# A change to a kernel

A Trainium2 kernel in Tile for eight cores. Each change is traced through the code before it is run; then its result is given, and at the end why.

## The inputs

From the reference program:

~~~python
kernel_name = 'mk_recurrent_d1_jaxref_r8_281d79'
~~~

The reference program's inputs, by name, type and shape, before any split over the cores:

~~~text
L0_attn_x: bfloat16 [16, 256, 128]
L0_attn_Wq: bfloat16 [128, 128]
L0_attn_Aq: bfloat16 [128, 8]
L0_attn_Bq: bfloat16 [8, 128]
L0_attn_Wk: bfloat16 [128, 128]
L0_attn_Ak: bfloat16 [128, 8]
L0_attn_Bk: bfloat16 [8, 128]
L0_attn_Wv: bfloat16 [128, 128]
L0_attn_Av: bfloat16 [128, 8]
L0_attn_Bv: bfloat16 [8, 128]
L0_attn_Wp: bfloat16 [128, 128]
L0_ffn_W1: bfloat16 [8, 128, 512]
L0_ffn_b1: bfloat16 [8, 512]
L0_ffn_W2: bfloat16 [8, 512, 128]
L0_ffn_b2: bfloat16 [8, 128]
L0_ffn_Wr: bfloat16 [128, 8]
L0_ffn_br: bfloat16 [8]
~~~

## The kernel

This version passes the check below.

~~~python
import numpy as np
import ml_dtypes
import concourse.bass as bass
import concourse.tile as tile
from concourse import mybir
from concourse.libnrt import PhysicalAddress, get_dma_mask_from_physical, logical_to_physical_core_id
BF = mybir.dt.bfloat16
F16 = mybir.dt.float16
F32 = mybir.dt.float32
ACTF = mybir.ActivationFunctionType
OP = mybir.AluOpType
AX = mybir.AxisListType
NEG = -1.0e30
MROW = 11
MSC = 64.0
def input_shard_spec():
    return {"L0_attn_x": (("core_a", "core_b", "hbm"), None, None)}
def _bc(ap, axis, n):
    shape = list(ap.shape)
    shape[axis] = n
    return ap.broadcast_to(shape)
def _consts():
    ident = np.eye(128)
    k = np.arange(32)[:, None]
    c = np.arange(32)[None, :]
    u = np.arange(224)[None, :]
    tri1 = np.where((c > k) | (k == 31), NEG, 0.0)
    win1 = np.where(k == 31, u < 96, (u - 96 == k)).astype(np.float64)
    tri2 = np.where((k > c) | (k == 0), NEG, 0.0)
    win2 = np.where(k == 0, u >= 128, (u - 96 == k)).astype(np.float64)
    mc = np.tile(np.concatenate([tri1, tri2, win1, win2], axis=1), (4, 1))
    jt = np.zeros((128, 256))
    for p in range(128):
        if p % 32 in (8, 9, 10):
            jt[p] = np.arange(256)
        if p % 32 == MROW:
            jt[p] = MSC
    start = 2.0 ** (-(2.0 ** (-(4 - 3))))
    slopes = [np.float32(start * start**i) for i in range(16)]
    al = np.zeros((128, 4), np.float32)
    for g in range(4):
        for r in range(4):
            s = np.float32(slopes[4 * g + r])
            for k in range(3):
                part = np.float32(s.astype(ml_dtypes.bfloat16))
                al[32 * r + 8 + k, g] = -part
                s = np.float32(s - part)
    rank = np.tile(8.0 - np.arange(8), (128, 1))
    return (
        np.concatenate([ident, al, rank], axis=1).astype(ml_dtypes.bfloat16),
        np.concatenate([jt, mc], axis=1).astype(ml_dtypes.bfloat16),
    )
def kernel(tc, ins, outs):
    nc = tc.nc
    x_d = ins["L0_attn_x"]
    out = outs[0]
    ca_np, cb_np = _consts()
    ca_d = nc.inline_tensor(ca_np, name="ca")
    cb_d = nc.inline_tensor(cb_np, name="cb")
    with (
        tc.sbuf_pool(name="s", bufs=1) as s,
        tc.sbuf_pool(name="w", bufs=2) as w,
        tc.psum_pool(name="pa", bufs=2) as pa,
        tc.psum_pool(name="pf", bufs=2) as pf,
        tc.psum_pool(name="py", bufs=1) as py,
        tc.psum_pool(name="pm", bufs=1) as pm,
    ):
        x = s.tile([128, 2, 2, 128], BF, name="x")
        ca = s.tile([128, 140], BF, name="ca")
        cb = s.tile([128, 768], BF, name="cb")
        la = s.tile([128, 3, 32], BF, name="la")
        lb = s.tile([128, 128], BF, name="lb")
        wqkv = s.tile([128, 3, 128], BF, name="wqkv")
        wp = s.tile([128, 128], BF, name="wp")
        wr = s.tile([128, 8], BF, name="wr")
        br = s.tile([128, 8], BF, name="br")
        b1 = s.tile([8, 512], BF, name="b1")
        b2 = s.tile([8, 128], BF, name="b2")
        w1 = s.tile([128, 8, 512], BF, name="w1")
        w2 = s.tile([128, 8, 4, 128], BF, name="w2")
        nc.vector.memset(la[:], 0.0)
        nc.sync.dma_start(out=x[:], in_=x_d[:, :, :].rearrange("b (p c) d -> p b c d", c=2))
        nc.scalar.dma_start(out=ca[:], in_=ca_d[:, :])
        for i, n in enumerate("qkv"):
            (nc.sync, nc.sync, nc.scalar)[i].dma_start(out=la[:, i, 0:8], in_=ins["L0_attn_A" + n][:, :])
            nc.gpsimd.dma_start(out=lb[32 * i : 32 * i + 8, :], in_=ins["L0_attn_B" + n][:, :])
        for i, n in enumerate("qkv"):
            (nc.scalar, nc.sync, nc.sync)[i].dma_start(out=wqkv[:, i], in_=ins["L0_attn_W" + n][:, :])
        nc.sync.dma_start(out=wr[:], in_=ins["L0_ffn_Wr"][:, :])
        nc.sync.dma_start(out=cb[:], in_=cb_d[:, :])
        nc.gpsimd.dma_start(out=br[:], in_=_bc(ins["L0_ffn_br"][:].unsqueeze(0), 0, 128))
        nc.sync.dma_start(out=b1[:], in_=ins["L0_ffn_b1"][:, :])
        nc.sync.dma_start(out=wp[:], in_=ins["L0_attn_Wp"][:, :])
        for h in range(2):
            es = slice(4 * h, 4 * h + 4)
            nc.sync.dma_start(out=w1[:, es], in_=ins["L0_ffn_W1"][es].rearrange("e d h -> d e h"))
            nc.sync.dma_start(out=w2[:, es], in_=ins["L0_ffn_W2"][es].rearrange("e (p c) d -> p e c d", c=4))
        nc.sync.dma_start(out=b2[:], in_=ins["L0_ffn_b2"][:, :])
        ident = ca[:, 0:128]
        alb = ca[:, 128:132]
        rank = ca[:, 132:140]
        jt = cb[:, 0:256]
        tri = cb[:, 256:320].rearrange("p (m c) -> p m c", m=2)
        win = cb[:, 320:768].rearrange("p (m u) -> p m u", m=2)
        tiny = s.tile([128, 4], F32, name="tiny")
        mhalf = s.tile([128, 4], F32, name="mhalf")
        wz = s.tile([128, 512], BF, name="wz")
        every = [s.tile([128, 7, 256], BF, name=f"every{b}") for b in range(2)]
        nc.vector.memset(tiny[:], 1.0)
        nc.vector.memset(wz[:], 0.0)
        tiny3 = s.tile([128, 4], F32, name="tiny3")
        nc.scalar.activation(tiny3[:], tiny[:], ACTF.Exp)
        nc.gpsimd.memset(mhalf[:], -0.5)
        psel = s.tile([128, 16, 32], BF, name="psel")
        nc.vector.memset(psel[:], 0.0)
        nc.vector.memset(every[0][:], 0.0)
        nc.vector.memset(every[1][:, 3:7], 0.0)
        nc.gpsimd.memset(every[1][:, 0:3], 0.0)
        ones = s.tile([128, 128], BF, name="ones")
        nc.gpsimd.memset(ones[:], 1.0)
        nc.gpsimd.tensor_copy(psel[:, :, 0:8], ident.rearrange("p (h d) -> p h d", d=8))
        psel = psel[:].rearrange("p h d -> p (h d)")
        nm = [s.tile([128, 128], BF, name=f"nm{i}") for i in range(2)]
        for i in range(2):
            nc.gpsimd.memset(nm[i][:], 0.0)
        v1 = s.tile([128, 4, 16, 9], F16, name="v1")
        pz = py.tile([128, 512], F32, name="pz", tag="y")
        for _ in range(7):
            nc.tensor.matmul(pz[:], wz[:, 0:128], wz[:], start=True, stop=True)
        al = s.tile([128, 4], F32, name="al")
        st = s.tile([128, 4, 6], F32, name="st")
        mv = s.tile([128, 4, 2], F32, name="mv")
        ve = s.tile([128, 4], F32, name="ve")
        rstd = s.tile([128, 4], F32, name="rstd")
        nmr = s.tile([128, 1], F32, name="nmr")
        xn = s.tile([128, 4, 128], F16, name="xn")
        xc = x[:].rearrange("p b c d -> p (b c) d")
        aT = s.tile([96, 128], BF, name="aT")
        xT = s.tile([128, 4, 128], BF, name="xT")
        we = s.tile([128, 3, 128], F16, name="we")
        wqT = s.tile([128, 512], F16, name="wqT")
        wkT = s.tile([128, 512], F16, name="wkT")
        wvT = s.tile([128, 128], F16, name="wvT")
        xnT = s.tile([128, 2, 256], F16, name="xnT")
        xnT2 = xnT[:].rearrange("d b t -> d (b t)")
        wpT = s.tile([128, 128], BF, name="wpT")
        lg = s.tile([128, 5, 8], F32, name="lg")
        lgc = s.tile([128, 4, 8], F32, name="lgc")
        lmx = s.tile([128, 4], F32, name="lmx")
        eqm = s.tile([128, 4, 8], F32, name="eqm")
        idx = s.tile([128, 4], BF, name="idx")
        idxb = s.tile([128, 2, 256], BF, name="idxb")
        b1T = s.tile([128, 4, 8], F32, name="b1T")
        qT = [s.tile([128, 2, 256], F16, name=f"qT{g}") for g in range(4)]
        kT = [s.tile([128, 2, 256], F16, name=f"kT{g}") for g in range(4)]
        with tc.manual_schedule(
            engines={mybir.EngineType.PE, mybir.EngineType.DVE, mybir.EngineType.Activation, mybir.EngineType.Pool}
        ):
            for c in range(4):
                nc.vector.bn_stats(st[:, c], xc[:, c])
            for c in range(4):
                nc.vector.bn_aggr(mv[:, c], st[:, c])
            nc.vector.tensor_scalar(ve[:], mv[:, :, 1], 1e-5, None, OP.add)
            nc.gpsimd.tensor_tensor(rstd[:], ve[:], mhalf[:], OP.pow)
            nc.vector.tensor_copy(al[:], alb)
            paT = pf.tile([96, 128], BF, name="paT", tag="f")
            nc.tensor.transpose(paT[:], la[:].rearrange("p n r -> p (n r)"), ident)
            nc.scalar.activation(aT[:], paT[:], ACTF.Copy, scale=2.0)
            pt = pf.tile([128, 4, 128], BF, name="pt", tag="f")
            for c in range(4):
                nc.tensor.transpose(pt[:, c], xc[:, c], ident)
            nc.scalar.copy(xT[:], pt[:])
            pab = pa.tile([128, 2, 512], F32, name="pab", tag="a")
            pav = pm.tile([128, 128], F32, name="pav", tag="m")
            for i in range(3):
                dst = pab[:, i, 0:128] if i < 2 else pav[:]
                nc.tensor.matmul(dst, aT[32 * i : 32 * i + 8, :], lb[32 * i : 32 * i + 8, :], start=True, stop=True)
            nc.vector.tensor_tensor(we[:, 0:2], pab[:, :, 0:128], wqkv[:, 0:2], OP.add)
            pwq = pf.tile([128, 512], F32, name="pwq", tag="f")
            nc.tensor.matmul(pwq[:], we[:, 0], psel, start=True, stop=True)
            pwk = pf.tile([128, 512], F32, name="pwk", tag="f")
            nc.tensor.matmul(pwk[:], we[:, 1], psel, start=True, stop=True)
            prl = pa.tile([128, 2, 512], F32, name="prl", tag="a")
            rl = prl[:, 0, 0:40].rearrange("p (n e) -> p n e", e=8)
            for c in range(4):
                nc.tensor.matmul(rl[:, c], xT[:, c], wr[:], start=True, stop=True)
            nc.tensor.matmul(rl[:, 4], ones[:], wr[:], start=True, stop=True)
            nc.vector.scalar_tensor_tensor(nmr[:], mv[:, 3:4, 0], -1.0, rstd[:, 3:4], OP.mult, OP.mult)
            nc.scalar.activation(xn[:, 3], xc[:, 3], ACTF.Identity, bias=nmr[:], scale=rstd[:, 3:4])
            for c in range(3):
                nc.vector.tensor_scalar(xn[:, c], xc[:, c], mv[:, c, 0:1], rstd[:, c : c + 1], OP.subtract, OP.mult)
            nc.vector.tensor_tensor(we[:, 2], pav[:], wqkv[:, 2], OP.add)
            ptn0 = py.tile([128, 2, 128], F32, name="ptn0", tag="y")
            ptn1 = pm.tile([128, 2, 128], F32, name="ptn1", tag="m")
            for c in range(2):
                nc.tensor.matmul(ptn0[:, c], xn[:, c], ident, start=True, stop=True)
            nc.tensor.matmul(ptn1[:, 1], xn[:, 3], ident, start=True, stop=True)
            nc.tensor.matmul(ptn1[:, 0], xn[:, 2], ident, start=True, stop=True)
            nc.scalar.activation(wqT[:], pwq[:], ACTF.Copy, scale=1.0 / np.sqrt(8.0))
            nc.vector.tensor_copy(wkT[:], pwk[:])
            nc.scalar.copy(xnT[:, 0].rearrange("d (p c) -> d p c", c=2), ptn0[:].rearrange("d c p -> d p c"))
            nc.vector.tensor_copy(xnT[:, 1].rearrange("d (p c) -> d p c", c=2), ptn1[:].rearrange("d c p -> d p c"))
            nc.scalar.copy(lg[:], rl)
            nc.gpsimd.tensor_tensor(lgc[:], _bc(mv[:, :, 0:1], 2, 8), _bc(lg[:, 4:5], 1, 4), OP.mult)
            nc.gpsimd.tensor_tensor(lgc[:], lg[:, 0:4], lgc[:], OP.subtract)
            nc.gpsimd.tensor_tensor(lgc[:], lgc[:], _bc(rstd[:].unsqueeze(2), 2, 8), OP.mult)
            nc.gpsimd.tensor_tensor(lgc[:], lgc[:], _bc(br[:].unsqueeze(1), 1, 4), OP.add)
            nc.gpsimd.memset(v1[:], 1.0)
            def qk(g):
                pool, tag = ((pf, "f"), (pf, "f")) if g % 2 == 0 else ((py, "y"), (pm, "m")), None
                (p0, t0), (p1, t1) = pool
                pq = p0.tile([128, 512], F32, name="pq", tag=t0)
                pk = p1.tile([128, 512], F32, name="pk", tag=t1)
                nc.tensor.matmul(pq[:], wqT[:, g * 128 : g * 128 + 128], xnT2, start=True, stop=True)
                nc.tensor.matmul(pk[:], wkT[:, g * 128 : g * 128 + 128], xnT2, start=True, stop=True)
                nc.scalar.activation(
                    qT[g][:].rearrange("p b t -> p (b t)"), pq[:], ACTF.Identity, bias=al[:, g : g + 1]
                )
                nc.vector.tensor_tensor(
                    kT[g][:], pk[:].rearrange("p (b t) -> p b t", b=2), _bc(jt.unsqueeze(1), 1, 2), OP.add
                )
            qk(0)
            nc.vector.tensor_reduce(lmx[:], lgc[:], axis=AX.X, op=OP.max)
            nc.vector.tensor_tensor(eqm[:], lgc[:], _bc(lmx[:].unsqueeze(2), 2, 8), OP.is_equal)
            nc.gpsimd.tensor_tensor(eqm[:], eqm[:], _bc(rank.unsqueeze(1), 1, 4), OP.mult)
            qk(1)
            nc.vector.tensor_reduce(idx[:], eqm[:], axis=AX.X, op=OP.max)
            pwv = pa.tile([128, 2, 512], F32, name="pwv", tag="a")
            nc.tensor.matmul(pwv[:, 0, 0:128], we[:, 2], ident, start=True, stop=True)
            b1v = b1[:].rearrange("e (p c) -> e p c", c=4)
            for c in range(4):
                nc.tensor.matmul(pwv[:, 1, 8 * c : 8 * c + 8], b1v[:, :, c], ident[0:8, 0:8], start=True, stop=True)
            pwp = pwv[:, 1, 64:128].bitcast(BF)
            nc.tensor.transpose(pwp, wp[:], ident)
            nc.scalar.activation(wpT[:], pwp, ACTF.Copy, scale=0.5)
            nc.scalar.copy(wvT[:], pwv[:, 0, 0:128])
            nc.scalar.copy(b1T[:].rearrange("p c e -> p (c e)"), pwv[:, 1, 0:32])
            pidx = pf.tile([128, 2, 2, 128], F32, name="pidx", tag="f")
            for c in range(4):
                nc.tensor.matmul(
                    pidx[:, c // 2, c % 2], _bc(idx[:, c : c + 1], 1, 128), ident, start=True, stop=True
                )
            nc.scalar.copy(
                idxb[:].rearrange("d b (p c) -> d b c p", c=2), pidx[:]
            )
        xm = s.tile([128, 8, 512], BF, name="xm")
        idxb2 = idxb[:].rearrange("d b t -> d (b t)")
        def ffn_mask(e):
            mk = w.tile([128, 512], BF, name="mk", bufs=4)
            nc.vector.tensor_scalar(mk[:], idxb2, float(8 - e), None, OP.is_equal)
            nc.gpsimd.tensor_tensor(xm[:, e], mk[:], xnT2, OP.mult)
        def vproj():
            ps = pf.tile([128, 4, 128], F32, name="pv", tag="f")
            for c in range(4):
                nc.tensor.matmul(ps[:, c], xnT2[:, c * 128 : c * 128 + 128], wvT[:], start=True, stop=True)
            nc.scalar.copy(v1[:, :, :, 0:8], ps[:].rearrange("p c (h d) -> p c h d", d=8))
        yacc = {}
        hq = []
        def ffn_up(n, act):
            e, c = divmod(n, 4)
            w1v = w1[:, e].rearrange("d (p c) -> d p c", c=4)
            ps = pf.tile([128, 512], F32, name="ph", tag="f")
            nc.tensor.matmul(ps[:], w1v[:, :, c], xm[:, e], start=True, stop=True)
            h = w.tile([128, 512], BF, name="h", bufs=4)
            if act:
                nc.scalar.activation(h[:], ps[:], ACTF.Relu, bias=b1T[:, c, e : e + 1])
            else:
                nc.vector.tensor_scalar(h[:], ps[:], b1T[:, c, e : e + 1], 0.0, OP.add, OP.max)
            hq.append((e, c, h))
        def ffn_down():
            e, c, h = hq.pop(0)
            if "y" not in yacc:
                yacc["y"] = py.tile([128, 512], F32, name="yT", tag="y")
            yT = yacc["y"]
            nc.tensor.matmul(yT[:], w2[:, e, c], h[:], start=(e == 0 and c == 0), stop=False)
            if e == 7 and c == 3:
                ob = _bc(ones[0:8, 0:1], 1, 512)
                nc.tensor.matmul(yT[:], b2[:], ob, start=False, stop=True)
        mx = [s.tile([128, 4, 4, 3], F32, name=f"mx{b}") for b in range(2)]
        def rows(n):
            b, g, rr = n // 8, (n // 2) % 4, n % 2
            return b, g, rr
        def masks(S, k, r, m):
            rg = slice(32 * r, 32 * r + 32)
            for blk in range(4):
                dg = S[:, k].rearrange("p (n c) -> p n c", c=128)[:, 0:4:2, 32 * blk : 32 * blk + 32]
                yield dg, win[rg, m, 96 - 32 * blk : 224 - 32 * blk], _bc(tri[rg, m : m + 1], 1, 2)
        def s1(n):
            b, g, rr = rows(n)
            S = pa.tile([128, 2, 512], F32, name="S", tag="a")
            ops = []
            for k in range(2):
                r = 2 * rr + k
                q = qT[g][32 * r : 32 * r + MROW, b]
                kk = kT[g][32 * r : 32 * r + MROW, b]
                ops.append([
                    (S[:, k, 128:384], q[:, 128:256], kk[:, 0:256]),
                    (S[:, k, 0:128], q[:, 0:128], kk[:, 0:128]),
                    *masks(S, k, r, 0),
                ])
            return S, ops
        def emit(lists):
            for t, step in enumerate(zip(*lists)):
                for dst, lh, rh in step:
                    nc.tensor.matmul(dst, lh, rh, start=t == 0, stop=t == len(lists[0]) - 1, skip_group_check=True)
        def rowmax(n, S):
            b, g, rr = rows(n)
            nc.vector.tensor_reduce(
                mx[b][:, g, 2 * rr : 2 * rr + 2, :],
                S[:, :, 0:384].rearrange("p k (n c) -> p k n c", c=128),
                axis=AX.X,
                op=OP.max,
            )
        def fold(n):
            b, g, rr = rows(n)
            m = mx[b][:, g, 2 * rr : 2 * rr + 2]
            t = nm[n % 2]
            nc.vector.tensor_copy(t[:, 0:2], m[:, :, 0])
            nc.vector.tensor_tensor(t[:, 2:4], m[:, :, 1], m[:, :, 2], OP.max)
        mts = {}
        NDMA = 13
        sel4 = s.tile([128, 4], F16, name="sel4")
        nc.gpsimd.tensor_scalar(sel4[:], ident[:, 0:4], MSC, None, OP.mult)
        def fold_b(n):
            b, g, rr = rows(n)
            if "m" not in yacc:
                yacc["m"] = pm.tile([128, 512], F32, name="mall", tag="m")
            ps = yacc["m"][:, 384:448].bitcast(BF)
            nc.tensor.transpose(ps, nm[n % 2][:], ident)
            mt = w.tile([128, 128], F16, name="mT", bufs=4)
            nc.scalar.activation(mt[:], ps, ACTF.Copy, scale=-1.0 / MSC)
            if n < NDMA:
                p0 = 64 * rr + MROW
                for q in range(2):
                    nc.sync.dma_start(
                        out=qT[g][p0 : p0 + 33 : 32, b, 128 * q : 128 * q + 128], in_=mt[2 * q : 2 * q + 2, :]
                    )
            else:
                mts[n] = mt
        o = s.tile([128, 2, 2, 128], BF, name="o")
        oT = s.tile([128, 2, 256], BF, name="oT")
        pend = {}
        po = {}
        def s2(n):
            b, g, rr = rows(n)
            S = pa.tile([128, 2, 512], F32, name="S", tag="a")
            hi = MROW + 1 if n < NDMA else MROW
            ops = []
            for k in range(2):
                r = 2 * rr + k
                q = qT[g][32 * r : 32 * r + hi, b]
                kk = kT[g][32 * r : 32 * r + hi, b]
                ops.append([
                    (S[:, k, 0:256], kk[:, 0:128], q[:, 0:256]),
                    (S[:, k, 256:384], kk[:, 128:256], q[:, 128:256]),
                    *masks(S, k, r, 1),
                ])
            return S, ops
        def submax(n, S):
            if n >= NDMA:
                for k in range(2):
                    for blk in range(3):
                        c = k if blk == 0 else 2 + k
                        nc.tensor.matmul(
                            S[:, k, 128 * blk : 128 * blk + 128],
                            _bc(sel4[:, c : c + 1], 1, 128),
                            mts[n][:],
                            start=False,
                            stop=False,
                            skip_group_check=True,
                        )
        def probs(n, S):
            P = w.tile([128, 2, 384], F16, name="P", bufs=3)
            nc.scalar.activation(P[:], S[:, :, 0:384], ACTF.Exp)
            pend[n] = P
        def pv(n):
            b, g, rr = rows(n)
            P = pend.pop(n)
            if n % 8 == 0:
                po[b] = yacc["m"][:, 0:288].rearrange("p (q h d) -> p q h d", q=2, h=16)
            p = po[b]
            for k in range(2):
                hh = 4 * g + 2 * rr + k
                nc.tensor.matmul(p[:, 0, hh], P[:, k, 0:128], v1[:, 2 * b, hh], start=True, stop=True, skip_group_check=True)
                nc.tensor.matmul(p[:, 1, hh], P[:, k, 128:256], v1[:, 2 * b, hh], start=True, stop=False, skip_group_check=True)
                nc.tensor.matmul(p[:, 1, hh], P[:, k, 256:384], v1[:, 2 * b + 1, hh], start=False, stop=True, skip_group_check=True)
        def norm(b, h0, h1):
            p = po[b][:, :, h0:h1]
            rc = w.tile([128, 2, 16], F32, name="rc")
            r = rc[:, :, 0 : h1 - h0]
            nc.vector.reciprocal(r, p[:, :, :, 8])
            nc.vector.tensor_tensor(
                o[:, b].rearrange("p q (h d) -> p q h d", d=8)[:, :, h0:h1],
                p[:, :, :, 0:8],
                _bc(r.unsqueeze(3), 3, 8),
                OP.mult,
            )
        def norm_b(b):
            pt = pf.tile([128, 2, 128], BF, name="poT", tag="f")
            for qb in range(2):
                nc.tensor.transpose(pt[:, qb], o[:, b, qb], ident)
            nc.vector.tensor_copy(oT[:, b], pt[:].rearrange("d q t -> d (q t)"))
        th = s.tile([128, 512], F32, name="th")
        gT = s.tile([128, 2, 256], BF, name="gT")
        gt = s.tile([128, 2, 2, 128], BF, name="gt")
        def gate():
            yT = yacc["y"]
            nc.scalar.activation(th[:], yT[:], ACTF.Tanh, scale=0.5)
            nc.vector.scalar_tensor_tensor(gT[:].rearrange("d b t -> d (b t)"), th[:], 1.0, yT[:], OP.add, OP.mult)
        def gate_b():
            pt = pf.tile([128, 2, 2, 128], BF, name="pgt", tag="f")
            for b in range(2):
                gv = gT[:, b].rearrange("d (p c) -> d p c", c=2)
                for c in range(2):
                    nc.tensor.transpose(pt[:, b, c], gv[:, :, c], ident)
            nc.vector.tensor_copy(gt[:], pt[:])
        res = s.tile([128, 2, 2, 128], BF, name="res")
        def final(b):
            ps = pf.tile([128, 2, 128], F32, name="pao", tag="f")
            ov = oT[:, b].rearrange("d (p c) -> d p c", c=2)
            for c in range(2):
                nc.tensor.matmul(ps[:, c], ov[:, :, c], wpT[:], start=True, stop=True)
            t = w.tile([128, 2, 128], BF, name="t")
            nc.vector.tensor_tensor(t[:], ps[:], gt[:, b], OP.mult)
            nc.vector.tensor_tensor(res[:, b], t[:], x[:, b], OP.add)
        def send(cc, b):
            for arm in tc.SwitchCoreId([mybir.EngineType.Pool], n=256):
                base = arm.logical - arm.logical % 8
                rank_ = arm.logical % 8
                phys0 = logical_to_physical_core_id(base, arm.node_id_4) % 128
                if rank_ == 0:
                    inc = 0
                    for r in range(1, 8):
                        ph = logical_to_physical_core_id(base + r, arm.node_id_4) % 128
                        inc += bin(get_dma_mask_from_physical(ph, phys0)).count("1")
                    if b == 0:
                        cc.wait_entry_barrier(synchronizes=[e[:] for e in every])
                    cc.wait_inc(cc.sems[b], inc, acquire=[every[b][:]])
                else:
                    me = int(arm) % 128
                    pa0 = PhysicalAddress.from_phys(phys0)
                    cc.remote_dma(
                        every[b][:, rank_ - 1],
                        res[:, b].rearrange("p c d -> p (c d)"),
                        remote_sem=cc.sems[b],
                        pid=pa0.pnc,
                        routing_id=pa0.rid,
                        dma_engine_mask=get_dma_mask_from_physical(me, phys0),
                    )
        SK = 3
        N = 16
        st_ = {"f": 0}
        def up(*acts):
            for act in acts:
                if st_["f"] < 32:
                    ffn_up(st_["f"], act)
                    st_["f"] += 1
        def down(keep):
            while len(hq) > keep:
                ffn_down()
        with tc.collective(replica_groups=[list(range(8))], shared_outs=[e[:] for e in every], sems=2) as cc:
            with tc.manual_schedule(engines={mybir.EngineType.PE, mybir.EngineType.DVE, mybir.EngineType.Activation, mybir.EngineType.Pool}):
                for i in range(N):
                    j = i - SK
                    if i == 1:
                        pz = pa.tile([128, 2, 512], F32, name="pz2", tag="a")
                        for _ in range(4):
                            nc.tensor.matmul(pz[:, 0], wz[:, 0:128], wz[:], start=True, stop=True)
                    Sa, ops = s1(i)
                    Sb = None
                    if j >= 0:
                        Sb, ops2 = s2(j)
                        ops = ops + ops2
                    emit(ops)
                    if i >= 1:
                        fold_b(i - 1)
                    rowmax(i, Sa)
                    fold(i)
                    if j >= 0:
                        probs(j, Sb)
                    if i == 0:
                        ffn_mask(0)
                        qk(2)
                        qk(3)
                        ffn_mask(1)
                    if i == 1:
                        vproj()
                    if 1 <= i < 4:
                        ffn_mask(2 * i)
                        ffn_mask(2 * i + 1)
                    if 2 <= i < 7:
                        up(True)
                        down(1)
                    else:
                        down(0)
                    if j - 1 >= 0:
                        pv(j - 1)
                        if j - 1 == 7:
                            norm(0, 0, 16)
                        if j - 1 == 8:
                            norm_b(0)
                    if 2 <= i < 7:
                        up(False, True)
                    elif i >= 1:
                        up(True, False)
                down(0)
                gate()
                S13, ops = s2(13)
                emit(ops)
                submax(13, S13)
                probs(13, S13)
                fold_b(15)
                S14, ops = s2(14)
                emit(ops)
                submax(14, S14)
                probs(14, S14)
                pv(12)
                pv(13)
                norm(1, 0, 12)
                gate_b()
                S15, ops = s2(15)
                emit(ops)
                submax(15, S15)
                probs(15, S15)
                final(0)
                pv(14)
                pv(15)
                norm(1, 12, 16)
                norm_b(1)
                final(1)
            for b in range(2):
                send(cc, b)
        orow = out[:, :, :].rearrange("b (p c) d -> p b (c d)", c=2)
        nc.sync.dma_start(out=orow[:, 0:1], in_=res[:, 0:1].rearrange("p b c d -> p b (c d)"))
        nc.sync.dma_start(out=orow[:, 2:16:2], in_=every[0][:])
        nc.scalar.dma_start(out=orow[:, 1:2], in_=res[:, 1:2].rearrange("p b c d -> p b (c d)"))
        nc.scalar.dma_start(out=orow[:, 3:9:2], in_=every[1][:, 0:3])
        nc.sync.dma_start(out=orow[:, 9:16:2], in_=every[1][:, 3:7])
~~~

## The check

Each version is built for the chip and then run in the instruction-level simulator with its race detector on. The run must end, and the outputs must be finite and agree with the reference within bounds. A version can fail by a data race, a semaphore race, a deadlock, NaN or inf, wrong values, a read of memory that it has not written, or a refusal by the build. The simulator fills memory that was never written with NaN and refuses most reads of bytes that still belong to an earlier tile. Tile gives a tile its slot at its first write; tiles of one tag take their slots in the order in which the code first writes them, while other ready work may be reordered; a deadlock over slots is found when the kernel is built. The race detector takes semaphore waits and drains, with what follows from them, as order. Queue order serves between TensorE's matmuls and transposes, except in the row-tile case below; on another engine it does not order a compute instruction's write after an earlier compute instruction's read, whatever the distance. It also counts as data races, when nothing orders them, two engines on one PSUM bank and 32-partition quadrant, reads included; two matmuls from different row tiles of one tiling mode into one bank and quadrant; and two Pool instructions in which different Q7 cores both read or both write the same 16 partitions, the cores being counted from each operand's start partition. A wait on an engine's compute instruction covers its earlier compute instructions. Most reads of SBUF or PSUM bytes last written under another tensor's name are refused, padding included.

## Change 1, to the kernel above

~~~diff
--- before.py
+++ after.py
@@ -13,6 +13,7 @@
 NEG = -1.0e30
 MROW = 11
 MSC = 64.0
+CAP = 128
 def input_shard_spec():
     return {"L0_attn_x": (("core_a", "core_b", "hbm"), None, None)}
 def _bc(ap, axis, n):
@@ -46,36 +47,48 @@
                 al[32 * r + 8 + k, g] = -part
                 s = np.float32(s - part)
     rank = np.tile(8.0 - np.arange(8), (128, 1))
+    base = np.tile(float(CAP) * np.arange(8), (128, 1))
+    before = np.arange(128)[:, None] < np.arange(128)[None, :]
+    p = np.arange(128)[:, None]
+    slot = np.concatenate([p + CAP * np.arange(8), CAP * p, CAP * p + CAP], axis=1)
     return (
-        np.concatenate([ident, al, rank], axis=1).astype(ml_dtypes.bfloat16),
-        np.concatenate([jt, mc], axis=1).astype(ml_dtypes.bfloat16),
+        np.concatenate([ident, al, rank, base], axis=1).astype(ml_dtypes.bfloat16),
+        np.concatenate([jt, mc, before], axis=1).astype(ml_dtypes.bfloat16),
+        np.arange(8 * CAP)[None, :].astype(np.float16),
+        slot.astype(np.float32),
     )
 def kernel(tc, ins, outs):
     nc = tc.nc
     x_d = ins["L0_attn_x"]
     out = outs[0]
-    ca_np, cb_np = _consts()
+    ca_np, cb_np, ci_np, cs_np = _consts()
     ca_d = nc.inline_tensor(ca_np, name="ca")
     cb_d = nc.inline_tensor(cb_np, name="cb")
+    ci_d = nc.inline_tensor(ci_np, name="ci")
+    cs_d = nc.inline_tensor(cs_np, name="cs")
     with (
         tc.sbuf_pool(name="s", bufs=1) as s,
         tc.sbuf_pool(name="w", bufs=2) as w,
         tc.psum_pool(name="pa", bufs=2) as pa,
-        tc.psum_pool(name="pf", bufs=2) as pf,
+        tc.psum_pool(name="pf", bufs=1) as pf,
+        tc.psum_pool(name="pg", bufs=1) as pg,
         tc.psum_pool(name="py", bufs=1) as py,
         tc.psum_pool(name="pm", bufs=1) as pm,
     ):
         x = s.tile([128, 2, 2, 128], BF, name="x")
-        ca = s.tile([128, 140], BF, name="ca")
-        cb = s.tile([128, 768], BF, name="cb")
+        ca = s.tile([128, 148], BF, name="ca")
+        cb = s.tile([128, 896], BF, name="cb")
+        ci = s.tile([128, 8 * CAP], F16, name="ci")
+        cs = s.tile([128, 10], F32, name="cs")
         la = s.tile([128, 3, 32], BF, name="la")
         lb = s.tile([128, 128], BF, name="lb")
         wqkv = s.tile([128, 3, 128], BF, name="wqkv")
         wp = s.tile([128, 128], BF, name="wp")
         wr = s.tile([128, 8], BF, name="wr")
         br = s.tile([128, 8], BF, name="br")
-        b1 = s.tile([8, 512], BF, name="b1")
-        b2 = s.tile([8, 128], BF, name="b2")
+        b1 = s.tile([128, 512], BF, name="b1")
+        cst = s.tile([128, 128], BF, name="cst")
+        nots = s.tile([128, 512], F16, name="nots")
         w1 = s.tile([128, 8, 512], BF, name="w1")
         w2 = s.tile([128, 8, 4, 128], BF, name="w2")
         nc.vector.memset(la[:], 0.0)
@@ -88,17 +101,19 @@
             (nc.scalar, nc.sync, nc.sync)[i].dma_start(out=wqkv[:, i], in_=ins["L0_attn_W" + n][:, :])
         nc.sync.dma_start(out=wr[:], in_=ins["L0_ffn_Wr"][:, :])
         nc.sync.dma_start(out=cb[:], in_=cb_d[:, :])
-        nc.gpsimd.dma_start(out=br[:], in_=_bc(ins["L0_ffn_br"][:].unsqueeze(0), 0, 128))
-        nc.sync.dma_start(out=b1[:], in_=ins["L0_ffn_b1"][:, :])
+        nc.sync.dma_start(out=br[:], in_=_bc(ins["L0_ffn_br"][:].unsqueeze(0), 0, 128))
+        nc.sync.dma_start(out=ci[:], in_=_bc(ci_d[:, :], 0, 128))
+        nc.sync.dma_start(out=cs[:], in_=cs_d[:, :])
         nc.sync.dma_start(out=wp[:], in_=ins["L0_attn_Wp"][:, :])
         for h in range(2):
             es = slice(4 * h, 4 * h + 4)
             nc.sync.dma_start(out=w1[:, es], in_=ins["L0_ffn_W1"][es].rearrange("e d h -> d e h"))
             nc.sync.dma_start(out=w2[:, es], in_=ins["L0_ffn_W2"][es].rearrange("e (p c) d -> p e c d", c=4))
-        nc.sync.dma_start(out=b2[:], in_=ins["L0_ffn_b2"][:, :])
         ident = ca[:, 0:128]
         alb = ca[:, 128:132]
         rank = ca[:, 132:140]
+        base = ca[:, 140:148]
+        before = cb[:, 768:896]
         jt = cb[:, 0:256]
         tri = cb[:, 256:320].rearrange("p (m c) -> p m c", m=2)
         win = cb[:, 320:768].rearrange("p (m u) -> p m u", m=2)
@@ -121,8 +136,6 @@
         nc.gpsimd.tensor_copy(psel[:, :, 0:8], ident.rearrange("p (h d) -> p h d", d=8))
         psel = psel[:].rearrange("p h d -> p (h d)")
         nm = [s.tile([128, 128], BF, name=f"nm{i}") for i in range(2)]
-        for i in range(2):
-            nc.gpsimd.memset(nm[i][:], 0.0)
         v1 = s.tile([128, 4, 16, 9], F16, name="v1")
         pz = py.tile([128, 512], F32, name="pz", tag="y")
         for _ in range(7):
@@ -149,8 +162,12 @@
         lmx = s.tile([128, 4], F32, name="lmx")
         eqm = s.tile([128, 4, 8], F32, name="eqm")
         idx = s.tile([128, 4], BF, name="idx")
-        idxb = s.tile([128, 2, 256], BF, name="idxb")
-        b1T = s.tile([128, 4, 8], F32, name="b1T")
+        oh = s.tile([128, 4, 8], BF, name="oh")
+        pc = s.tile([128, 4, 8], F32, name="pc")
+        sid = s.tile([128, 4], F32, name="sid")
+        sidh = s.tile([128, 4], F16, name="sidh")
+        sidb = s.tile([128, 512], F16, name="sidb")
+        flag = s.tile([128, 1], mybir.dt.int32, name="flag")
         qT = [s.tile([128, 2, 256], F16, name=f"qT{g}") for g in range(4)]
         kT = [s.tile([128, 2, 256], F16, name=f"kT{g}") for g in range(4)]
         with tc.manual_schedule(
@@ -166,7 +183,7 @@
             paT = pf.tile([96, 128], BF, name="paT", tag="f")
             nc.tensor.transpose(paT[:], la[:].rearrange("p n r -> p (n r)"), ident)
             nc.scalar.activation(aT[:], paT[:], ACTF.Copy, scale=2.0)
-            pt = pf.tile([128, 4, 128], BF, name="pt", tag="f")
+            pt = pg.tile([128, 4, 128], BF, name="pt", tag="g")
             for c in range(4):
                 nc.tensor.transpose(pt[:, c], xc[:, c], ident)
             nc.scalar.copy(xT[:], pt[:])
@@ -178,7 +195,7 @@
             nc.vector.tensor_tensor(we[:, 0:2], pab[:, :, 0:128], wqkv[:, 0:2], OP.add)
             pwq = pf.tile([128, 512], F32, name="pwq", tag="f")
             nc.tensor.matmul(pwq[:], we[:, 0], psel, start=True, stop=True)
-            pwk = pf.tile([128, 512], F32, name="pwk", tag="f")
+            pwk = pg.tile([128, 512], F32, name="pwk", tag="g")
             nc.tensor.matmul(pwk[:], we[:, 1], psel, start=True, stop=True)
             prl = pa.tile([128, 2, 512], F32, name="prl", tag="a")
             rl = prl[:, 0, 0:40].rearrange("p (n e) -> p n e", e=8)
@@ -206,76 +223,135 @@
             nc.gpsimd.tensor_tensor(lgc[:], lgc[:], _bc(rstd[:].unsqueeze(2), 2, 8), OP.mult)
             nc.gpsimd.tensor_tensor(lgc[:], lgc[:], _bc(br[:].unsqueeze(1), 1, 4), OP.add)
             nc.gpsimd.memset(v1[:], 1.0)
-            def qk(g):
-                pool, tag = ((pf, "f"), (pf, "f")) if g % 2 == 0 else ((py, "y"), (pm, "m")), None
-                (p0, t0), (p1, t1) = pool
-                pq = p0.tile([128, 512], F32, name="pq", tag=t0)
-                pk = p1.tile([128, 512], F32, name="pk", tag=t1)
+            for i in range(2):
+                nc.gpsimd.memset(nm[i][:], 0.0)
+            nc.gpsimd.memset(b1[:], 0.0)
+            nc.gpsimd.memset(cst[:], 0.0)
+            nc.gpsimd.memset(nots[:], 1.0)
+            def qk(g, bq, bk):
+                pq = bq[0].tile([128, 512], F32, name="pq", tag=bq[1])
+                pk = bk[0].tile([128, 512], F32, name="pk", tag=bk[1])
                 nc.tensor.matmul(pq[:], wqT[:, g * 128 : g * 128 + 128], xnT2, start=True, stop=True)
                 nc.tensor.matmul(pk[:], wkT[:, g * 128 : g * 128 + 128], xnT2, start=True, stop=True)
                 nc.scalar.activation(
                     qT[g][:].rearrange("p b t -> p (b t)"), pq[:], ACTF.Identity, bias=al[:, g : g + 1]
                 )
+                return pk
+            def kadd(g, pk):
                 nc.vector.tensor_tensor(
                     kT[g][:], pk[:].rearrange("p (b t) -> p b t", b=2), _bc(jt.unsqueeze(1), 1, 2), OP.add
                 )
-            qk(0)
+            rankb = _bc(rank.unsqueeze(1), 1, 4)
+            kadd(0, qk(0, (pf, "f"), (pg, "g")))
             nc.vector.tensor_reduce(lmx[:], lgc[:], axis=AX.X, op=OP.max)
             nc.vector.tensor_tensor(eqm[:], lgc[:], _bc(lmx[:].unsqueeze(2), 2, 8), OP.is_equal)
-            nc.gpsimd.tensor_tensor(eqm[:], eqm[:], _bc(rank.unsqueeze(1), 1, 4), OP.mult)
-            qk(1)
+            nc.vector.tensor_tensor(eqm[:], eqm[:], rankb, OP.mult)
             nc.vector.tensor_reduce(idx[:], eqm[:], axis=AX.X, op=OP.max)
+            nc.vector.tensor_tensor(oh[:], rankb, _bc(idx[:].unsqueeze(2), 2, 8), OP.is_equal)
+            pk1 = qk(1, (py, "y"), (pm, "m"))
             pwv = pa.tile([128, 2, 512], F32, name="pwv", tag="a")
             nc.tensor.matmul(pwv[:, 0, 0:128], we[:, 2], ident, start=True, stop=True)
-            b1v = b1[:].rearrange("e (p c) -> e p c", c=4)
-            for c in range(4):
-                nc.tensor.matmul(pwv[:, 1, 8 * c : 8 * c + 8], b1v[:, :, c], ident[0:8, 0:8], start=True, stop=True)
             pwp = pwv[:, 1, 64:128].bitcast(BF)
             nc.tensor.transpose(pwp, wp[:], ident)
+            nc.scalar.copy(wvT[:], pwv[:, 0, 0:128])
             nc.scalar.activation(wpT[:], pwp, ACTF.Copy, scale=0.5)
-            nc.scalar.copy(wvT[:], pwv[:, 0, 0:128])
-            nc.scalar.copy(b1T[:].rearrange("p c e -> p (c e)"), pwv[:, 1, 0:32])
-            pidx = pf.tile([128, 2, 2, 128], F32, name="pidx", tag="f")
+        nc.sync.dma_start(out=b1[0:8], in_=ins["L0_ffn_b1"][:, :])
+        nc.sync.dma_start(out=cst[32:40], in_=ins["L0_ffn_b2"][:, :])
+        sel = s.tile([128, 4, 8 * CAP], F16, name="sel")
+        selT = s.tile([128, 8, 512], F16, name="selT")
+        xg = s.tile([128, 8 * CAP], F16, name="xg")
+        Y = s.tile([128, 8, 128], BF, name="Y")
+        yacc = {}
+        b1v = b1[:].rearrange("e (p c) -> e p c", c=4)
+        def positions():
+            pp = pf.tile([128, 5, 8], F32, name="pp", tag="f")
+            nc.tensor.matmul(pp[:, 0:4], before, oh[:], start=True, stop=False, skip_group_check=True)
+            for k in range(1, 5):
+                nc.tensor.matmul(pp[:, k:5], ones[:], oh[:, 0 : 5 - k], start=False, stop=k == 4, skip_group_check=True)
+            return pp
+        def slots(pp):
+            nc.vector.scalar_tensor_tensor(
+                pc[:], pp[:, 0:4], CAP - 1.0, _bc(base.unsqueeze(1), 1, 4), OP.min, OP.add
+            )
+            nc.vector.tensor_reduce(flag[:], pp[:, 4], axis=AX.X, op=OP.max)
+            nc.vector.tensor_tensor(pc[:], pc[:], oh[:], OP.mult)
+            nc.vector.tensor_reduce(sid[:], pc[:], axis=AX.X, op=OP.add)
+            nc.vector.tensor_copy(sidh[:], sid[:])
+        def bcast_slots():
+            ps = pf.tile([128, 2, 2, 128], F32, name="psid", tag="f")
             for c in range(4):
                 nc.tensor.matmul(
-                    pidx[:, c // 2, c % 2], _bc(idx[:, c : c + 1], 1, 128), ident, start=True, stop=True
+                    ps[:, c // 2, c % 2], _bc(sidh[:, c : c + 1], 1, 128), ident, start=True, stop=True
                 )
-            nc.scalar.copy(
-                idxb[:].rearrange("d b (p c) -> d b c p", c=2), pidx[:]
-            )
-        xm = s.tile([128, 8, 512], BF, name="xm")
-        idxb2 = idxb[:].rearrange("d b t -> d (b t)")
-        def ffn_mask(e):
-            mk = w.tile([128, 512], BF, name="mk", bufs=4)
-            nc.vector.tensor_scalar(mk[:], idxb2, float(8 - e), None, OP.is_equal)
-            nc.gpsimd.tensor_tensor(xm[:, e], mk[:], xnT2, OP.mult)
+            nc.scalar.copy(sidb[:].rearrange("d (b p c) -> d b c p", b=2, c=2), ps[:])
         def vproj():
-            ps = pf.tile([128, 4, 128], F32, name="pv", tag="f")
+            ps = pg.tile([128, 4, 128], F32, name="pv", tag="g")
             for c in range(4):
                 nc.tensor.matmul(ps[:, c], xnT2[:, c * 128 : c * 128 + 128], wvT[:], start=True, stop=True)
             nc.scalar.copy(v1[:, :, :, 0:8], ps[:].rearrange("p c (h d) -> p c h d", d=8))
-        yacc = {}
-        hq = []
-        def ffn_up(n, act):
-            e, c = divmod(n, 4)
+        def select(c):
+            nc.vector.tensor_scalar(sel[:, c], ci[:], sid[:, c : c + 1], None, OP.is_equal)
+        def selectT(eng, e):
+            eng.tensor_scalar(selT[:, e], sidb[:], cs[:, e : e + 1], None, OP.is_equal)
+        def absent():
+            lt = w.tile([8, 512], F16, name="lt", bufs=1)
+            nc.vector.tensor_scalar(lt[:], sidb[0:8], cs[0:8, 8:9], None, OP.is_lt)
+            nc.vector.scalar_tensor_tensor(nots[0:8], sidb[0:8], cs[0:8, 9:10], lt[:], OP.is_ge, OP.add)
+        def gather(h):
+            ps = (pf, pg)[h].tile([128, 512], F32, name="pxg", tag="fg"[h])
+            cols = slice(512 * h, 512 * h + 512)
+            for c in range(4):
+                nc.tensor.matmul(ps[:], xn[:, c], sel[:, c, cols], start=c == 0, stop=c == 3)
+            if h == 0:
+                nc.scalar.copy(xg[:, cols], ps[:])
+            else:
+                nc.vector.tensor_copy(xg[:, cols], ps[:])
+        hs = {}
+        def up(e, act):
+            ps = pf.tile([128, 4, 128], F32, name="ph", tag="f")
             w1v = w1[:, e].rearrange("d (p c) -> d p c", c=4)
-            ps = pf.tile([128, 512], F32, name="ph", tag="f")
-            nc.tensor.matmul(ps[:], w1v[:, :, c], xm[:, e], start=True, stop=True)
-            h = w.tile([128, 512], BF, name="h", bufs=4)
+            for c in range(4):
+                nc.tensor.matmul(ps[:, c], w1v[:, :, c], xg[:, CAP * e : CAP * e + CAP], start=True, stop=False)
+                nc.tensor.matmul(ps[:, c], b1v[:, :, c], _bc(ident[:, e : e + 1], 1, CAP), start=False, stop=True)
+            h = w.tile([128, 4, 128], BF, name="h", bufs=3)
             if act:
-                nc.scalar.activation(h[:], ps[:], ACTF.Relu, bias=b1T[:, c, e : e + 1])
+                nc.scalar.activation(h[:], ps[:], ACTF.Relu)
             else:
-                nc.vector.tensor_scalar(h[:], ps[:], b1T[:, c, e : e + 1], 0.0, OP.add, OP.max)
-            hq.append((e, c, h))
-        def ffn_down():
-            e, c, h = hq.pop(0)
-            if "y" not in yacc:
+                nc.vector.tensor_scalar(h[:], ps[:], 0.0, None, OP.max)
+            hs[e] = h
+        def down(e):
+            q, i = divmod(e, 4)
+            if i == 0:
+                yacc["g"] = pg.tile([128, 4, 128], F32, name="pY", tag="g")
+            ps = yacc["g"]
+            for c in range(4):
+                nc.tensor.matmul(ps[:, i], hs[e][:, c], w2[:, e, c], start=c == 0, stop=c == 3)
+            if i == 3:
+                nc.vector.tensor_copy(Y[:, 4 * q : 4 * q + 4], ps[:])
+                nc.sync.dma_start(out=cst[4 * q : 4 * q + 4], in_=Y[CAP - 1 : CAP, 4 * q : 4 * q + 4])
+        def unsort(e):
+            if e == 0:
                 yacc["y"] = py.tile([128, 512], F32, name="yT", tag="y")
+            nc.tensor.matmul(yacc["y"][:], Y[:, e], selT[:, e], start=e == 0, stop=False)
+        def consts():
+            nc.tensor.matmul(yacc["y"][:], cst[:], nots[:], start=False, stop=True)
+        def dense():
             yT = yacc["y"]
-            nc.tensor.matmul(yT[:], w2[:, e, c], h[:], start=(e == 0 and c == 0), stop=False)
-            if e == 7 and c == 3:
-                ob = _bc(ones[0:8, 0:1], 1, 512)
-                nc.tensor.matmul(yT[:], b2[:], ob, start=False, stop=True)
+            for e in range(8):
+                ge = w.tile([128, 512], F16, name="ge", bufs=1)
+                xm = w.tile([128, 512], F16, name="xm", bufs=1)
+                nc.vector.tensor_scalar(ge[:], sidb[:], float(CAP * e), None, OP.is_ge)
+                nc.vector.scalar_tensor_tensor(ge[:], sidb[:], CAP * (e + 1.0), ge[:], OP.is_lt, OP.mult)
+                nc.vector.tensor_tensor(xm[:], ge[:], xnT2, OP.mult)
+                w1v = w1[:, e].rearrange("d (p c) -> d p c", c=4)
+                for c in range(4):
+                    ps = pf.tile([128, 512], F32, name="phd", tag="f")
+                    nc.tensor.matmul(ps[:], w1v[:, :, c], xm[:], start=True, stop=False)
+                    nc.tensor.matmul(ps[:], b1v[:, :, c], _bc(ident[:, e : e + 1], 1, 512), start=False, stop=True)
+                    h = w.tile([128, 512], BF, name="hd", bufs=2)
+                    nc.scalar.activation(h[:], ps[:], ACTF.Relu)
+                    nc.tensor.matmul(yT[:], w2[:, e, c], h[:], start=(e == 0 and c == 0), stop=False)
+            nc.tensor.matmul(yT[:], cst[32:40], _bc(ones[32:40, 0:1], 1, 512), start=False, stop=True)
         mx = [s.tile([128, 4, 4, 3], F32, name=f"mx{b}") for b in range(2)]
         def rows(n):
             b, g, rr = n // 8, (n // 2) % 4, n % 2
@@ -396,7 +472,7 @@
                 OP.mult,
             )
         def norm_b(b):
-            pt = pf.tile([128, 2, 128], BF, name="poT", tag="f")
+            pt = (pf, pg)[b].tile([128, 2, 128], BF, name="poT", tag="fg"[b])
             for qb in range(2):
                 nc.tensor.transpose(pt[:, qb], o[:, b, qb], ident)
             nc.vector.tensor_copy(oT[:, b], pt[:].rearrange("d q t -> d (q t)"))
@@ -408,7 +484,7 @@
             nc.scalar.activation(th[:], yT[:], ACTF.Tanh, scale=0.5)
             nc.vector.scalar_tensor_tensor(gT[:].rearrange("d b t -> d (b t)"), th[:], 1.0, yT[:], OP.add, OP.mult)
         def gate_b():
-            pt = pf.tile([128, 2, 2, 128], BF, name="pgt", tag="f")
+            pt = pg.tile([128, 2, 2, 128], BF, name="pgt", tag="g")
             for b in range(2):
                 gv = gT[:, b].rearrange("d (p c) -> d p c", c=2)
                 for c in range(2):
@@ -449,17 +525,9 @@
                     )
         SK = 3
         N = 16
-        st_ = {"f": 0}
-        def up(*acts):
-            for act in acts:
-                if st_["f"] < 32:
-                    ffn_up(st_["f"], act)
-                    st_["f"] += 1
-        def down(keep):
-            while len(hq) > keep:
-                ffn_down()
+        ENG = {mybir.EngineType.PE, mybir.EngineType.DVE, mybir.EngineType.Activation, mybir.EngineType.Pool}
         with tc.collective(replica_groups=[list(range(8))], shared_outs=[e[:] for e in every], sems=2) as cc:
-            with tc.manual_schedule(engines={mybir.EngineType.PE, mybir.EngineType.DVE, mybir.EngineType.Activation, mybir.EngineType.Pool}):
+            with tc.manual_schedule(engines=ENG):
                 for i in range(N):
                     j = i - SK
                     if i == 1:
@@ -479,31 +547,47 @@
                     if j >= 0:
                         probs(j, Sb)
                     if i == 0:
-                        ffn_mask(0)
-                        qk(2)
-                        qk(3)
-                        ffn_mask(1)
+                        pp = positions()
+                        kadd(1, pk1)
+                        slots(pp)
                     if i == 1:
+                        bcast_slots()
                         vproj()
-                    if 1 <= i < 4:
-                        ffn_mask(2 * i)
-                        ffn_mask(2 * i + 1)
-                    if 2 <= i < 7:
-                        up(True)
-                        down(1)
-                    else:
-                        down(0)
+                        select(0)
+                        select(1)
+                    if i == 2:
+                        kadd(2, qk(2, (py, "y"), (pg, "g")))
+                        select(2)
+                        for e in range(8):
+                            selectT(nc.gpsimd, e)
+                    if i == 3:
+                        select(3)
+                        absent()
+                    if i == 4:
+                        kadd(3, qk(3, (py, "y"), (pg, "g")))
+                        gather(0)
+                    if i == 5:
+                        gather(1)
+                    if 6 <= i < 14:
+                        up(i - 6, True)
+                    if i == 8:
+                        over = nc.values_load(flag[0:1, 0:1])
                     if j - 1 >= 0:
                         pv(j - 1)
                         if j - 1 == 7:
                             norm(0, 0, 16)
                         if j - 1 == 8:
                             norm_b(0)
-                    if 2 <= i < 7:
-                        up(False, True)
-                    elif i >= 1:
-                        up(True, False)
-                down(0)
+                    if 7 <= i < 15:
+                        down(i - 7)
+                    if 11 <= i < 15:
+                        unsort(i - 11)
+                for e in range(4, 8):
+                    unsort(e)
+                consts()
+            with tc.If(over >= CAP):
+                dense()
+            with tc.manual_schedule(engines=ENG):
                 gate()
                 S13, ops = s2(13)
                 emit(ops)
~~~

### Trace

1. The diff in order.
 - `_consts`: adds `base` to `ca` (140 to 148 columns), `before` to `cb` (768 to 896), `ci` (0..1023, fp16) and `cs` ([128,10], fp32).
 - Pools: `pf` goes from 2 buffers to 1, and `pg` (1) is new.
 - Tiles and loads: `ci`, `cs`, `cst`, `nots`; `b1` grows to 128 partitions; `b2` goes, its rows now in `cst[32:40]`; `br` moves to the sync queue.
 - Setup: the `nm` memsets move later; `pt` and `pwk` move to tag "g"; `idxb` and `b1T` go; `oh`, `pc`, `sid`, `sidh`, `sidb`, `flag` arrive.
 - `qk` is split into `qk` and `kadd`; the mask FFN becomes sort, gather, expert matmuls and unsort.
 - The main loop is rescheduled. `values_load` and `tc.If(over >= CAP): dense()` are added, and the manual schedule is cut in two.

2. PSUM space. `pa` holds 2 tiles of 2 banks, so 4 banks; `pf`, `pg`, `py`, `pm` take one each. The sum is 8, the bank count the Trainium skill gives. SBUF grows mainly by `sel` 8192, `selT` 8192, `ci`, `xg`, `Y` 2048 each, less the old `xm` 8192; the large tiles total well below half of a partition.

3. Constants. `ca` is 128+4+8+8 = 148. `cb` is 256+(32+32+224+224)+128 = 896, and `before = cb[:, 768:896]` matches. `slot` is 8+1+1 = 10 columns. Multiples of 128 up to 896 are exact in bf16, and integers to 1023 are exact in fp16.

4. Is the slot number right? In `positions`, the first matmul gives `pp[:, 0:4]` the count of earlier partitions, since `before[k, m]` is k < m. Its start clears the bank's bits and sets those of columns 0..31. For k=1, `pp[:, 1:5]` gets `oh[:, 0:4]`: columns 8..31 add and 32..39 have clear bits, so they are overwritten, as the Trainium skill's PSUM page states. k=2 adds chunks 0..2 to 2..4, and k=4 adds chunk 0 to chunk 4. Thus `pp[:, c]` has all chunks before c, and `pp[:, 4]` the expert totals. Nothing reads an unwritten column.

5. `slots`: `min(pos, 127) + base`, times `oh`, summed over experts, leaves one slot per token. `oh` has one bit, because `idx` is the largest rank among tied maxima and the ranks 8..1 are distinct. `scalar_tensor_tensor` has one PSUM input. `flag` is a max over integers written as int32, with no accumulation.

6. Token order. `psid[:, b, c, p]` is copied through "d (b p c) -> d b c p", giving column b*256+2p+c, the order of `xnT2`. `select` uses `sid[:, c]` with `xn[:, c]` in chunk order. `gather` contracts token partitions, so `xg[d, slot]` is right. `selT[p, e, tok]` tests `sidb == p + 128e`, and `unsort` contracts the slot. The orders agree.

7. Absent tokens. The removed code gave each token relu(b1) through the seven other experts. With at most 127 tokens, slot 127 of expert e receives a zero column, and row 127 of `Y` holds relu(b1[e])·W2. The transfer `cst[4q:4q+4] <- Y[127, 4q:4q+4]` copies it for e = 0..3, then 4..7. `nots[0:8]` is `sidb < 128p` plus `sidb >= 128p+128`, one exactly for absent tokens. Rows 32..39 of `nots` stay 1 and carry b2. At 128 tokens or more `over >= CAP` selects `dense`, which rewrites `yT` with start on its first matmul.

8. Shape of that DMA: out is [4,128] and in is [1,4,128]. Would the builder refuse it? Element counts agree at 512, and partition 127 alone is the source's dim 0. The Trainium skill does not state a shape-equality rule for a DMA, and the printed lines do not decide it. It remains a risk.

9. Unwritten bytes. `b1` and `cst` are matmul operands over all 128 partitions. `nc.gpsimd.memset(b1[:], 0.0)` and the `cst` memset precede the DMAs into rows 0:8 and 32:40 in the code, so Tile puts the semaphore between Pool and DMA. `nots` likewise is filled before `absent`. `nm` memsets still precede `fold(0)`. Both `b1` bias broadcasts read `ident`, loaded whole.

10. Slot order for "g": pt, pwk, pk0, pv (i=1), pk2 (i=2), pk3 (i=4), pxg (i=5), pY (i=7 to 10), pY (i=11 to 14), pgt, poT. Each has its reader emitted before the next one's first write. For "f": paT, pwq, pq0, pp, psid, pxg, ph at i=6..13 with poT after ph at i=12, phd, pao twice. Does `pk1`, held from before the loop in `pm`, block `mall`? `kadd(1, pk1)` is at i=0 and the first `fold_b` at i=1, so it is freed. `py` goes pz, ptn0, pq1, pq2, pq3, then `yT` at i=11. No cycle appears.

11. Timing of uses. Group 2 is first used by `s1(4)`, after `qk(2)` at i=2; group 3 by `s1(6)`, after i=4. `select(3)` at i=3 precedes `gather(0)` at i=4. `h` has 3 buffers and lives from trip e+6 to e+7. `unsort(0)` at i=11 follows `down(3)` at i=10, and `unsort(4)` follows the loop after `down(7)` at i=14.

12. Accumulation within a bank. In `up`, block c finishes its two matmuls before block c+1 clears the bits; in `down`, the four c for one i finish before the next i. The clears leave finished data alone.

13. Pool and row tiles. The new Pool operations all start at partition 0 over 128 partitions, so each Q7 core keeps its own 16. The 8-partition work of `absent` is on VectorE, with its SBUF inputs in one quadrant. The K=8 matmul at row 32 in `dense` is the only one of its row tile into `yT`, whose others have K=128.

14. The branch. `flag` is written at i=0 and loaded at i=8; Tile tracks that dependency. Tiles inside the branch are allocated there, and `yT`, written before, is read by `gate` afterwards through Tile's semaphores. The rest of attention resumes in a second manual schedule with the same instruction order.

15. Weighing: no certain fault was met. The riskiest new access is the read of `cst` by `consts`, closed by its full memset and the tracked DMAs; the reshaping DMA and the runtime branch carry the residual chance of a build refusal. The forecast is a pass.

Verdict before the run: it passes the check (chance of passing: 66 in 100).

### Result

The version passed the check.

## Why change 1 passed

A near version deadlocked:

~~~text
concourse.bass_interp.DeadlockException: Deadlock detected!
Tile poT_978 (needed by I-979, InstMatmult from kernel.py::477) is waiting for a slot of tag 'g' of pool 'pg' (bufs=1); all of that tag's slots are held by pY_918.
If the tiles on a line above must be live at the same time, raise bufs= for their tag or give some of them another tag.
Core 0, ins I-980, InstMatmult from kernel.py::477 deadlocked waiting for instruction I-979, InstMatmult from kernel.py::477 to start in instruction I-980
Core 0, ins I-981, InstTensorCopy from kernel.py::478 deadlocked waiting for instruction I-980, InstMatmult from kernel.py::477 to complete in instruction I-981
[cut]
~~~

From that version to this one:

~~~diff
--- before.py
+++ after.py
@@ -473,5 +473,5 @@
             )
         def norm_b(b):
-            pt = pg.tile([128, 2, 128], BF, name="poT", tag="g")
+            pt = (pf, pg)[b].tile([128, 2, 128], BF, name="poT", tag="fg"[b])
             for qb in range(2):
                 nc.tensor.transpose(pt[:, qb], o[:, b, qb], ident)
@@ -485,5 +485,5 @@
             nc.vector.scalar_tensor_tensor(gT[:].rearrange("d b t -> d (b t)"), th[:], 1.0, yT[:], OP.add, OP.mult)
         def gate_b():
-            pt = pf.tile([128, 2, 2, 128], BF, name="pgt", tag="f")
+            pt = pg.tile([128, 2, 2, 128], BF, name="pgt", tag="g")
             for b in range(2):
                 gv = gT[:, b].rearrange("d (p c) -> d p c", c=2)
~~~

The change could most easily have broken at the one-buffer tags: `pf` now has `bufs=1` and the new `pg` has `bufs=1`. A `pY` tile is first written by `down(e)` when e % 4 is 0 and is read out only when e % 4 is 3. `down(i - 7)` therefore keeps the second `pY` in tag "g" from trip 11 to trip 14.

`norm_b(0)` runs inside that span: `j - 1 == 8` gives i = 12. In this version `(pf, pg)[b]` sends its `poT` to tag "f". There `up(6, True)` has just had its `ph` read by the Relu, and the next `ph` comes at trip 13, after `poT` has been copied out. `norm_b(1)` uses "g", but only after the loop, after both `pY` tiles and `pgt`.

The near version took `poT` from "g" for both values of b. Its message says that `poT_978` waits for the slot of tag 'g', held by `pY_918`. On the queue the transposes of `poT` stand before `down(5)`, `down(6)` and `down(7)`, which must run before the copy into `Y` can free the slot. That is a cycle. The rule, from the message and the check text, is that a one-buffer tag must release its tile before the next tile's first write. The message does not name which `norm_b` call, but only `norm_b(0)`, at trip 12, falls inside the span of a `pY`; `norm_b(1)` comes after both have been copied out.

The move of `pgt` to "g" is not needed for this: it comes after the loop.

On a chip. No chip run of this version is shown, and a pass in the simulator leaves that open.

The trace in hindsight. The forecast was right. Step 10 decided it: it lists `pY` "i=11 to 14" and places "poT after ph at i=12" in tag "f", which is the separation that the near version lacked. The recount agrees: `down(4)` is at trip 11, `down(7)` at 14 and `norm_b(0)` at 12. It did not say that `poT` in "g" would have closed a cycle.

Step 8's doubt over the [4,128] and [1,4,128] DMA is settled: the build took it. Step 14 rests partly on a guess about how Tile handles tiles inside `tc.If`; the build accepts the branch, but the result does not show whether `dense()` was executed.

To carry over. When a PSUM pool is split into one-buffer tags, list for each tag the trips from a tile's first write to its last read, and check that no other tile of that tag is first written inside an accumulator's span.
